# A change to a kernel

A Trainium2 kernel in raw Bass for eight cores. Each change is traced through the code before it is run; then its result is given, and at the end why.

## The inputs

From the reference program:

~~~python
kernel_name = 'mk_prb_d1_jaxref_1024_4d715f'
def setup_inputs(seed: int = 0):
    np.random.seed(seed)
    _w = jnp.asarray
    def _L0_attn_setup():
        import jax, jax.numpy as jnp
        import numpy as np
        NUM_HEADS = 16
        EPS = 1e-05
        key = jax.random.key(seed)
        ks = jax.random.split(key, 9)
        B, S, D = (2, 2048, 1024)
        s = 1.0 / np.sqrt(D)
        return {'x': jax.random.normal(ks[0], (B, S, D), dtype=jnp.float32), 'Wq': jax.random.uniform(ks[1], (D, D), jnp.float32, -s, s), 'bq': jax.random.uniform(ks[2], (D,), jnp.float32, -s, s), 'Wk': jax.random.uniform(ks[3], (D, D), jnp.float32, -s, s), 'bk': jax.random.uniform(ks[4], (D,), jnp.float32, -s, s), 'Wv': jax.random.uniform(ks[5], (D, D), jnp.float32, -s, s), 'bv': jax.random.uniform(ks[6], (D,), jnp.float32, -s, s), 'Wo': jax.random.uniform(ks[7], (D, D), jnp.float32, -s, s), 'bo': jax.random.uniform(ks[8], (D,), jnp.float32, -s, s)}
    _L0_attn_in = _L0_attn_setup()
    def _L0_ffn_setup():
        import jax, jax.numpy as jnp
        import numpy as np
        LN_EPS = 1e-12
        key = jax.random.key(seed)
        ks = jax.random.split(key, 8)
        B, S, H, I, E = (4, 2048, 1024, 4096, 8)
        sH = 1.0 / np.sqrt(H)
        sI = 1.0 / np.sqrt(I)
        return {'hidden_states': jax.random.normal(ks[0], (B, S, H), dtype=jnp.float32), 'Wr': jax.random.uniform(ks[1], (E, H), jnp.float32, -sH, sH), 'W1': jax.random.uniform(ks[2], (E, H, I), jnp.float32, -sH, sH), 'b1': jax.random.uniform(ks[3], (E, I), jnp.float32, -sH, sH), 'Wo': jax.random.uniform(ks[4], (I, H), jnp.float32, -sI, sI), 'bo': jax.random.uniform(ks[5], (H,), jnp.float32, -sI, sI), 'gamma': jnp.ones((H,), jnp.float32), 'beta': jnp.zeros((H,), jnp.float32)}
    _L0_ffn_in = _L0_ffn_setup()
    _d = {
        "L0_attn_x": _L0_attn_in["x"],
        "L0_attn_Wq": _L0_attn_in["Wq"],
        "L0_attn_bq": _L0_attn_in["bq"],
        "L0_attn_Wk": _L0_attn_in["Wk"],
        "L0_attn_bk": _L0_attn_in["bk"],
        "L0_attn_Wv": _L0_attn_in["Wv"],
        "L0_attn_bv": _L0_attn_in["bv"],
        "L0_attn_Wo": _L0_attn_in["Wo"],
        "L0_attn_bo": _L0_attn_in["bo"],
        "L0_ffn_Wr": _L0_ffn_in["Wr"],
        "L0_ffn_W1": _L0_ffn_in["W1"],
        "L0_ffn_b1": _L0_ffn_in["b1"],
        "L0_ffn_Wo": _L0_ffn_in["Wo"],
        "L0_ffn_bo": _L0_ffn_in["bo"],
        "L0_ffn_gamma": _L0_ffn_in["gamma"],
        "L0_ffn_beta": _L0_ffn_in["beta"],
    }
    _x0 = _d["L0_attn_x"]
    _d["L0_attn_x"] = jax.random.normal(jax.random.fold_in(jax.random.key(seed), 1), (4, 4096, 1024), dtype=_x0.dtype)
    del _x0
    return _d
~~~

## The kernel

This version passes the check below. Parts that the changes do not touch are left out, as marked.

~~~python
import numpy as np
import ml_dtypes
from contextlib import ExitStack
import concourse.bass as bass
import concourse.mybir as mybir
from concourse.bass_utils import run_bass_kernel_spmd
F32 = mybir.dt.float32
BF16 = mybir.dt.bfloat16
I32 = mybir.dt.int32
AF = mybir.ActivationFunctionType
ALU = mybir.AluOpType
AX = mybir.AxisListType.X
BF = ml_dtypes.bfloat16
D = 1024
S = 4096
T = 2048
NE = 8
NP = 8
CAPS = [296, 288, 284, 272, 264, 260, 256, 256]
BASE = [sum(CAPS[:r]) for r in range(NE + 1)]
NSLOT = BASE[NE]
NBLK = NSLOT // 128
NPASS = 8
XA = [(0, 296, 584)[r % 3] for r in range(NE)]
XR = 868
HR = 768
EPS1 = 1e-5
EPS3 = 1e-12
def groups_first():
    out = []
    for k in range(3):
        out.append([("Q", k), ("K", k), ("K", 4 + k), ("V", k), ("NQ", k), ("NK", k),
                    ("V", 4 + k), ("NK", 4 + k)])
    out.append([("Q", 3), ("K", 3), ("K", 7), ("NQ", 3), ("NK", 3), ("NK", 7), ("V", 3), ("V", 7)])
    return out
def groups_fill(g):
    out = [("Q", i) for i in range(4)] + [("K", i) for i in range(8)]
    out += [("V", 0), ("V", 1), ("NQ", 0), ("NQ", 1), ("NK", 0), ("NK", 1), ("V", 2), ("V", 3)]
    out += [("NK", 2), ("NK", 3)] + [("V", i) for i in range(4, 8)]
    if g == 1:
        out.append(("RT", 0))
    return out
def twos_fill(g):
    seq = groups_fill(g)
    return [tuple(seq[i:i + 2]) for i in range(0, len(seq), 2)]
def n_units(kind):
    return 8 if kind in ("Q", "K", "V") else 1
def base_of(g):
    return 0 if g == 0 else 32 + 26 * (g - 1) + (1 if g >= 2 else 0)
def index_of(g):
    seq = [x for blk in groups_first() for x in blk] if g == 0 else groups_fill(g)
    return {key: base_of(g) + i for i, key in enumerate(seq)}
TILE0 = "33730" "33334" "0" "333322" "333322" "0" "22222222"
TILE1 = "33730" "3333433334" "0" "3333433334" "0" "33334"
TILE2 = "33730" "3333433334" "0" "220" "000" "220" "3322222"
TILE3 = "33730" "220" "3333433334" "0" "333322333322" "0"
STEPS = TILE0 + TILE1 + TILE2 + TILE3
STEPS0 = "33334" + TILE0[5:] + TILE1 + TILE2 + "33730" "220" "3333433334" "0" "3333433334" "0" "22"
def fill_plan(g):
    plan, r = [[] for _ in range(128)], 0
    table = STEPS if g else STEPS0
    for two in twos_fill(g + 1):
        for phase in range(2):
            h = 0
            while h < 2 * n_units(two[0][0]):
                take = int(table[r])
                while take > 0:
                    both = h % 2 == 0 and take >= 2
                    plan[r].append((two, phase, h // 2, 2 if both else h % 2))
                    h += 2 if both else 1
                    take -= 2 if both else 1
                r += 1
            assert h == 2 * n_units(two[0][0])
        assert r == 128 or table[r] == "0", r
        r += 1
    return plan
def build():
    nc = bass.Bass("TRN2", target_bir_lowering=False)
    x_h = nc.dram_tensor("xseq", [S, D], F32, kind="ExternalInput").ap()
    wq_h = nc.dram_tensor("wq_c", [NP, 128, 1024], F32, kind="ExternalInput").ap()
    wk_h = nc.dram_tensor("wk_c", [NP, 128, 1024], F32, kind="ExternalInput").ap()
    wv_h = nc.dram_tensor("wv_c", [NP, 128, 1024], F32, kind="ExternalInput").ap()
    wo_h = nc.dram_tensor("wo_c", [128, 8 * 1024], F32, kind="ExternalInput").ap()
    sm_h = nc.dram_tensor("small_c", [128, 24], F32, kind="ExternalInput").ap()
    b1_h = nc.dram_tensor("b1_c", [NE * 128, 32], F32, kind="ExternalInput").ap()
    wr_h = nc.dram_tensor("wr_c", [128, 256], F32, kind="ExternalInput").ap()
    w1_h = nc.dram_tensor("w1_c", [NE * 16, 128, 2048], F32, kind="ExternalInput").ap()
    wo2_h = nc.dram_tensor("wo2_c", [16, 128, 2048], F32, kind="ExternalInput").ap()
    bo_h = nc.dram_tensor("bo_b", [128, D], F32, kind="ExternalInput").ap()
    bo2_h = nc.dram_tensor("bo2_b", [128, D], F32, kind="ExternalInput").ap()
    ga_h = nc.dram_tensor("ga_b", [128, D], F32, kind="ExternalInput").ap()
    be_h = nc.dram_tensor("be_b", [128, D], F32, kind="ExternalInput").ap()
    y_h = nc.dram_tensor("y", [T, D], F32, kind="ExternalOutput").ap()
    xn_scr = nc.dram_tensor("xn_scr", [T, D], BF16, kind="Internal").ap()
    res_scr = nc.dram_tensor("res_scr", [T, D], F32, kind="Internal").ap()
    w1bf = nc.dram_tensor("w1bf", [NE * 16 * 128, 2048], BF16, kind="Internal").ap()
    wo2bf = nc.dram_tensor("wo2bf", [16, 128, 2048], BF16, kind="Internal").ap()
    cf = np.zeros((128, 161), dtype=np.float32)
    cf[:, 0:128] = np.eye(128)
    cf[:, 128:136] = 8.0 - np.arange(8)
    cf[:, 136:144] = np.array(BASE[:NE]) - 1.0
    cf[:, 153:161] = CAPS
    cf[:, 144] = np.arange(128)
    for e in range(8):
        cf[e::32, 145 + e] = 1.0
    iota_c = nc.inline_tensor(np.ascontiguousarray(np.broadcast_to(np.arange(128, dtype=np.float32), (128, 128))),
                              name="iota_c").ap()
    cf_c = nc.inline_tensor(cf, name="cf_c").ap()
    cb = np.zeros((128, 384), dtype=BF)
    cb[:, 0:128] = np.eye(128)
    cb[:64, 128:192] = 1
    cb[64:, 192:256] = 1
    cb[:, 256:384] = np.triu(np.ones((128, 128)))
    cb_c = nc.inline_tensor(cb, name="cb_c").ap()
    ctx = ExitStack()
    with ctx:
        E = ctx.enter_context
        def sb(stack, name, cols, dt):
            return stack.enter_context(nc.sbuf_tensor(name, [128, cols], dt))
        constf = sb(ctx, "constf", 161, F32)
        constb = sb(ctx, "constb", 384, BF16)
        small = sb(ctx, "small", 24, F32)
        b1s = sb(ctx, "b1s", 256, F32)
        idf, w8, bcol = constf[:, 0:128], constf[:, 128:136], constf[:, 136:144]
        ccol = constf[:, 153:161]
        iota, rowid = constf[:, 0:128], constf[:, 144:145]
        idb, bones, up = constb[:, 0:128], constb[:, 128:256], constb[:, 256:384]
        four = constf[:, 145:153]
        bqs, bks, bvs = small[:, 0:8], small[:, 8:16], small[:, 16:24]
        tiny = sb(ctx, "tiny", 125, F32)
        used = [0]
        def part(cols):
            used[0] += cols
            return tiny[:, used[0] - cols:used[0]]
        epsA = part(1)
        epsC = part(1)
        bn = [part(12) for j in range(2)]
        mv = [part(2) for j in range(2)]
        sd = [part(1) for j in range(2)]
        rs = [part(1) for j in range(2)]
        nmr = [part(1) for j in range(2)]
        mvp = [part(4) for j in range(2)]
        sdp = [part(2) for j in range(2)]
        rsp = [part(2) for j in range(2)]
        nmp = [part(2) for j in range(2)]
        bnx = part(12)
        mvx = part(2)
        rsx = [part(1) for j in range(2)]
        nmx = [part(1) for j in range(2)]
        nta = part(1)
        ntb = part(1)
        mx = part(12)
        mq = part(1)
        mk = part(1)
        msw = part(1)
        msi = sb(ctx, "msi", 1, I32)
        negm = [part(1) for j in range(2)]
        srow = part(16)
        sblk = part(16)
        npi = sb(ctx, "npi", 1, I32)
        widx = sb(ctx, "widx", NE * 16, I32)
        bidx = sb(ctx, "bidx", NE, I32)
        idxg = sb(ctx, "idxg", NBLK, I32)
        idxs = sb(ctx, "idxs", NBLK, I32)
        st_x = ExitStack()
        xnT = sb(st_x, "xnT", 8 * S, BF16)
        st_x.close()
        wo2 = sb(ctx, "wo2", 32 * 1024, BF16)
        st_a = ExitStack()
        O_u = sb(st_a, "O_u", 16 * 1024, BF16)
        wo = sb(st_a, "wo", 8 * 1024, BF16)
        st_a.close()
        st_a = ExitStack()
        xtf = [sb(st_a, f"xtf{j}", D, F32) for j in range(2)]
        st_a.close()
        st_a = ExitStack()
        xe = [sb(st_a, f"xe{j}", D, BF16) for j in range(3)]
        xeT = sb(st_a, "xeT", 7168, BF16)
        xb = [sb(st_a, f"xb{j}", D, F32) for j in range(3)]
        rb = [sb(st_a, f"rb{j}", D, F32) for j in range(2)]
        gas = sb(st_a, "gas", D, F32)
        bes = sb(st_a, "bes", D, F32)
        st_a.close()
        st_a = ExitStack()
        oneR2 = sb(st_a, "oneR2", 2048, BF16)
        oneB2 = sb(st_a, "oneB2", 16 * 3 * NBLK, BF16)
        lsum2 = sb(st_a, "lsum2", 3 * NBLK, F32)
        ltok2 = sb(st_a, "ltok2", NBLK, F32)
        lout2 = sb(st_a, "lout2", NBLK, F32)
        st_a.close()
        E(nc.sbuf_tensor("ow_region", [128, 24 * 1024], BF16))
        st_w = ExitStack()
        stAB = sb(st_w, "stAB", 1024, F32)
        stA, stB = stAB[:, 0:512], stAB[:, 512:1024]
        lsb = [stA[:, j * 128:(j + 1) * 128] for j in range(2)]
        wrt = stB[:, 0:256]
        sums = sb(st_w, "sums", 512, F32)
        rec = sb(st_w, "rec", 512, F32)
        ones = sb(st_w, "ones", 128, BF16)
        smask = sb(st_w, "smask", 128, F32)
        lg = sb(st_w, "lg", 128, F32)
        lm = sb(st_w, "lm", 16, F32)
        eq = sb(st_w, "eq", 128, F32)
        oh = sb(st_w, "oh", 128, BF16)
        pc = sb(st_w, "pc", 256, F32)
        cum = sb(st_w, "cum", 128, F32)
        rk = sb(st_w, "rk", 128, F32)
        rsel = sb(st_w, "rsel", 16, F32)
        dsel = sb(st_w, "dsel", 16, F32)
        cnp = sb(st_w, "cnp", 8, F32)
        ckey = sb(st_w, "ckey", 8, F32)
        crank = sb(st_w, "crank", 8, F32)
        cpass = sb(st_w, "cpass", 8, F32)
        cbase = sb(st_w, "cbase", 8, F32)
        ccap = sb(st_w, "ccap", 8, F32)
        cperm = sb(st_w, "cperm", 8, F32)
        pair = sb(st_w, "pair", 64, F32)
        pmat = sb(st_w, "pmat", 64, F32)
        jump = sb(st_w, "jump", 16, F32)
        ctok = sb(st_w, "ctok", 16, F32)
        st_w.close()
        st_w = ExitStack()
        sb(st_w, "upto_rec", 2048, F32)
        oneR = sb(st_w, "oneR", 2048, BF16)
        oneB = sb(st_w, "oneB", 16 * 3 * NBLK, BF16)
        lsum = sb(st_w, "lsum", 3 * NBLK, F32)
        ltok = sb(st_w, "ltok", NBLK, F32)
        lout = sb(st_w, "lout", NBLK, F32)
        P6 = sb(st_w, "P6", 1024, BF16)
        st_w.close()
        w1r = [sb(ctx, f"w1r{j}", 2048, BF16) for j in range(4)]
        st_b = ExitStack()
        KT = [None, None]
        QT = [None, None]
        V = [None, None]
        KT[0] = sb(st_b, "KT0", S, BF16)
        QT[0] = sb(st_b, "QT0", T, BF16)
        V[0] = sb(st_b, "V0", 32 * 192, BF16)
        wqkv = [sb(st_b, f"wqkv{j}", 3072, BF16) for j in range(2)]
        sqq = sb(st_b, "sqq", 2048, BF16)
        st_c = ExitStack()
        KT[1] = sb(st_c, "KT1", S, BF16)
        QT[1] = sb(st_c, "QT1", T, BF16)
        V[1] = sb(st_c, "V1", 32 * 192, BF16)
        P = [sb(st_c, f"P{j}", 1024, BF16) for j in range(6)] + [P6]
        st_c.close()
        st_c = ExitStack()
        xnf = [sb(st_c, f"xnf{j}", D, F32) for j in range(2)]
        xnb = [sb(st_c, f"xnb{j}", D, BF16) for j in range(2)]
        xt = [sb(st_c, f"xt{j}", D, F32) for j in range(6)]
        st_c.close()
        st_b.close()
        st_b = ExitStack()
        rt = [None] * 16
        for j in range(7, 16):
            rt[j] = sb(st_b, f"rt{j}", D, F32)
        bos = sb(st_b, "bos", D, F32)
        for j in (5, 6, 4, 0, 1, 2, 3):
            rt[j] = sb(st_b, f"rt{j}", D, F32)
        st_b.close()
        st_b = ExitStack()
        hT = sb(st_b, "hT", 32 * HR, BF16)
        bo2s = sb(st_b, "bo2s", D, F32)
        w1r += [sb(st_b, f"w1r{j}", 2048, BF16) for j in range(4, 8)]
        xg = [sb(st_b, f"xg{j}", D, F32) for j in range(2)]
        st_b.close()
        def ps(stack, name, cols, dt):
            return stack.enter_context(nc.psum_tensor(name, [128, cols], dt))
        pa = ExitStack()
        sc = [ps(pa, f"sc{j}", 1024, F32) for j in range(2)]
        accAB = ps(pa, "accAB", 1024, F32)
        acc = [accAB[:, 0:512], accAB[:, 512:1024]]
        fbAB = ps(pa, "fbAB", 1024, F32)
        fb = [fbAB[:, 0:512], fbAB[:, 512:1024]]
        pa.close()
        pa = ExitStack()
        tp1 = [ps(pa, f"tp1_{j}", 1024, F32) for j in range(2)]
        pb = ps(pa, "pb", 1024, BF16)
        lgp = ps(pa, "lgp", 512, F32)
        pa.close()
        pa = ExitStack()
        yp = [ps(pa, f"yp{j}", 1024, F32) for j in range(2)]
        zp = [ps(pa, f"zp{j}", 512, F32) for j in range(2)]
        xp = [ps(pa, f"xp{j}", 1024, BF16) for j in range(2)]
        pa.close()
        def sem(name):
            return E(nc.semaphore(name))
        s_sm = sem("s_sm")
        s_wr = sem("s_wr")
        s_cst = sem("s_cst")
        s_bos = sem("s_bos")
        s_ms = sem("s_ms")
        s_xl = [sem(f"s_xl{j}") for j in range(6)]
        s_st = sem("s_st")
        s_sq = sem("s_sq")
        s_nm = sem("s_nm")
        s_np = sem("s_np")
        s_to = sem("s_to")
        s_tp = sem("s_tp")
        s_xf = sem("s_xf")
        s_xo = sem("s_xo")
        s_xp = sem("s_xp")
        s_rp = sem("s_rp")
        s_rc = sem("s_rc")
        s_rt = sem("s_rt")
        s_nr = sem("s_nr")
        s_xns = [sem(f"s_xns{j}") for j in range(2)]
        s_w = [sem(f"s_w{j}") for j in range(2)]
        s_F = sem("s_F")
        s_E = sem("s_E")
        s_E0 = sem("s_E0")
        s_sqr = sem("s_sqr")
        s_ng = sem("s_ng")
        s_S = sem("s_S")
        s_P = sem("s_P")
        s_X = sem("s_X")
        s_H = sem("s_H")
        s_V = sem("s_V")
        s_cp = sem("s_cp")
        s_O = sem("s_O")
        s_d = sem("s_d")
        s_lg = sem("s_lg")
        s_oh = sem("s_oh")
        s_dst = sem("s_dst")
        s_ix = sem("s_ix")
        s_b1 = sem("s_b1")
        s_io = sem("s_io")
        s_li = sem("s_li")
        s_lp = sem("s_lp")
        s_wo = sem("s_wo")
        s_w1c = [sem(f"s_w1c{j}") for j in range(4)]
        s_wo2c = sem("s_wo2c")
        s_wo2 = sem("s_wo2")
        s_op = sem("s_op")
        s_ob = sem("s_ob")
        s_rl = sem("s_rl")
        s_os = sem("s_os")
        s_osq = sem("s_osq")
        s_or = sem("s_or")
        s_oa = sem("s_oa")
        s_rs = [sem(f"s_rs{j}") for j in range(3)]
        s_gb = sem("s_gb")
        f_li = sem("f_li")
        f_lp = sem("f_lp")
        f_ix = sem("f_ix")
        f_g = [sem(f"f_g{j}") for j in range(3)]
        f_T = sem("f_T")
        f_X = sem("f_X")
        f_w = [sem(f"f_w{j}") for j in range(8)]
        f_Z = sem("f_Z")
        f_G = sem("f_G")
        f_Y = sem("f_Y")
        f_Ye = sem("f_Ye")
        f_x = sem("f_x")
        f_xa = sem("f_xa")
        f_be = sem("f_be")
        f_rb = [sem(f"f_rb{j}") for j in range(2)]
        f_xg = [sem(f"f_xg{j}") for j in range(2)]
        f_vs = sem("f_vs")
        f_sq = sem("f_sq")
        f_o = sem("f_o")
        f_sc = [sem(f"f_sc{j}") for j in range(3)]
        f_all = [f_li, f_lp, f_ix, *f_g, f_T, f_X, *f_w, f_Z, f_G, f_Y, f_Ye, f_x, f_xa, f_be, *f_rb, *f_xg,
                 f_vs, f_sq, f_o, *f_sc]
        b_in = sem("b_in")
        b_go = sem("b_go")
        b_out = sem("b_out")
        idx = [index_of(g) for g in range(NP)]
        plans = [fill_plan(g) for g in range(NP - 1)]
        n_groups = base_of(NP)
        pos_last = {g: max(idx[g].values()) for g in range(NP)}
        out_ve, out_se, n_ve, n_se = {}, {}, 0, 0
        for g in range(NP):
            for key, f in sorted(idx[g].items(), key=lambda kv: kv[1]):
                if g == 0 and key[0] in ("Q", "K"):
                    n_se += 1
                    out_se[f] = n_se
                else:
                    if g == 0 or (f - base_of(g)) % 2 == 0:
                        n_ve += 1
                    out_ve[f] = n_ve
        done_at = []
        for g in range(NP - 1):
            at = {}
            for n in range(128):
                for two, phase, u, part in plans[g][n]:
                    if (phase, u) == (1, n_units(two[0][0]) - 1) and part:
                        at.setdefault(n, []).append(two)
            done_at.append(at)
        def squares_upto(g, key):
            kind, i = key
            if g == 0:
                return 3 * (i % 4) + (1 if kind == "NQ" else 2 if i < 4 else 3)
            return 12 + 3 * (g - 1) + (1 if kind == "NQ" else 2 if i < 2 else 3)
        def square_slot(g, key):
            kind, i = key
            if g == 0:
                return 0 if kind == "NQ" else 1 if i < 4 else 2
            return i % 2
        def blocks_of_step(e):
            return list(range(BASE[e - 1] // 128, BASE[e] // 128)) if e >= 1 else []
        def loads_of_step(e):
            if e + 1 >= NE:
                return []
            return list(range(-(-BASE[e + 1] // 128), -(-BASE[e + 2] // 128)))
        def experts_upto(b):
            return next(e for e in range(1, NE + 1) if BASE[e] >= 128 * (b + 1))
        def pe_times():
            at, now = {("T", b): 0.0 for b in range(3)}, 0.0
            for e in range(NE):
                outs = [(b, oc) for b in blocks_of_step(e) for oc in range(32)]
                for ic in range(32):
                    now += CAPS[e] / 300
                    at["Z", e * 32 + ic] = now
                    if ic % 8 == 4 and ic // 8 >= 1 and ic // 8 - 1 < len(loads_of_step(e)):
                        now += 0.5
                        at["T", loads_of_step(e)[ic // 8 - 1]] = now
                    for b, oc in outs[ic * len(outs) // 32:(ic + 1) * len(outs) // 32]:
                        now += 0.43
                        if oc == 31:
                            at["Y", b] = now
            for b in blocks_of_step(NE):
                now += 13.8
                at["Y", b] = now
            return at
        def pool_order():
            at = pe_times()
            todo = [(at["Z", 2 * (k - 8) + 1], ("W", k)) for k in range(8, NE * 16)]
            todo += [(at["T", b - 3] + 1.0, ("XE", b)) for b in range(3, NBLK)]
            todo += [(at["Y", b - 3] + 7.0 if b >= 3 else at["Y", 0] - 12.0 - 8.0 * (2 - b), ("X", b))
                     for b in range(NBLK)]
            todo += [(at["Y", b] + 11.0, ("SC", b)) for b in range(NBLK)]
            todo += [(at["Y", b - 2] + 11.1 if b >= 2 else at["Y", 0] - 27.0 + 8.0 * b, ("RES", b))
                     for b in range(NBLK)]
            return [what for _, what in sorted(todo, key=lambda x: x[0])]
        block = E(nc.Block())
        def meet(eng):
            eng.sem_inc(b_in, 1)
            eng.wait_ge(b_go, 1)
            eng.sem_inc(b_out, 1)
        @block.sync
        def _(sy):
            for i in range(32):
                row = (i // 2) * 128 + (T if i % 2 else 0)
                if i >= 6:
                    sy.wait_ge(s_np if i % 2 else s_nm, i // 2 - 2)
                sy.dma_start(out=xt[i % 6][:, :], in_=x_h[row:row + 128, :]).then_inc(s_xl[i % 6], 16)
            sy.wait_ge(s_to, 16)
            sy.dma_start(out=iota, in_=iota_c[:, :]).then_inc(s_io, 16)
            sy.wait_ge(s_F, n_groups)
            sy.dma_start(out=bos[:, :], in_=bo_h[:, :]).then_inc(s_bos, 16)
            sy.wait_ge(s_wo2c, 16 * 16)
            for c in range(16):
                sy.wait_ge(s_P, 128 * (NP - 1) + 6 * c + 1)
                sy.dma_start(out=wo2[:, c * 2048:(c + 1) * 2048], in_=wo2bf[c]).then_inc(s_wo2, 16)
            for tt in range(16):
# ... lines 457 to 465 left out
        def gp_gather_xe(ge, b):
            if b >= 3:
                ge.wait_ge(f_T, b - 2)
            ge.indirect_dma_start(
                out=xe[b % 3][:, :], out_offset=None, in_=xn_scr[:, :],
                in_offset=bass.IndirectOffsetOnAxis(idxg[:, b:b + 1], 0)).then_inc(f_g[b % 3], 16)
        def gp_gather_x(ge, b):
            if b >= 2:
                ge.wait_ge(f_xa, b - 1)
            ge.indirect_dma_start(
                out=xg[b % 2][:, :], out_offset=None, in_=x_h[0:T, :],
                in_offset=bass.IndirectOffsetOnAxis(idxg[:, b:b + 1], 0)).then_inc(f_xg[b % 2], 16)
        def gp_gather_res(ge, b):
            if b >= 2:
                ge.wait_ge(f_o, b - 1)
            ge.indirect_dma_start(
                out=rb[b % 2][:, :], out_offset=None, in_=res_scr[:, :],
                in_offset=bass.IndirectOffsetOnAxis(idxg[:, b:b + 1], 0)).then_inc(f_rb[b % 2], 16)
        def gp_scatter(ge, b):
            ge.wait_ge(f_o, b + 1)
            ge.indirect_dma_start(
                out=y_h[:, :], out_offset=bass.IndirectOffsetOnAxis(idxs[:, b:b + 1], 0),
                in_=xb[b % 3][:, :], in_offset=None,
                bounds_check=T - 1, oob_is_err=False).then_inc(f_sc[b % 3], 16)
        def gp_weights(ge, k):
            if k >= 8:
                ge.wait_ge(f_Z, 2 * (k - 8) + 2)
            ge.indirect_dma_start(
                out=w1r[k % 8][:, :], out_offset=None, in_=w1bf[:, :],
                in_offset=bass.IndirectOffsetOnAxis(widx[:, k:k + 1], 0)).then_inc(f_w[k % 8], 16)
# ... lines 496 to 512 left out
            def load_w(g):
                ge.dma_start(out=wqkv[g % 2][:, 0:1024], in_=wq_h[g]).then_inc(s_w[g % 2], 16)
                ge.dma_start(out=wqkv[g % 2][:, 1024:2048], in_=wk_h[g]).then_inc(s_w[g % 2], 16)
                ge.dma_start(out=wqkv[g % 2][:, 2048:3072], in_=wv_h[g]).then_inc(s_w[g % 2], 16)
# ... lines 517 to 534 left out
            def cast_w1(k):
                if k >= 4:
                    ge.wait_ge(s_w1c[k % 4], 16 * (k // 4))
                ge.dma_start(out=w1bf[k * 128:(k + 1) * 128, :], in_=w1_h[k]).then_inc(s_w1c[k % 4], 16)
# ... lines 539 to 596 left out
        def te_block_in(te, b):
            te.wait_ge(f_g[b % 3], 16 * (b // 3 + 1))
            if b >= 2:
                te.wait_ge(f_X, b - 1)
            for kc in range(8):
                ins = te.transpose(xp[b % 2][:, kc * 128:(kc + 1) * 128],
                                   xe[b % 3][:, kc * 128:(kc + 1) * 128], idb[:, :])
            ins.then_inc(f_T, 1)
# ... lines 605 to 620 left out
        def te_out(te, b, ic):
            if ic == 0:
                te.wait_ge(f_G, 32 * experts_upto(b))
                if b >= 2:
                    te.wait_ge(f_Ye, b - 1)
            lo = ic * HR + (b * 128) % HR
            for hb in range(2):
                ins = te.matmul(yp[b % 2][:, hb * 512:(hb + 1) * 512], hT[:, lo:lo + 128],
                                wo2[:, ic * 1024 + hb * 512:ic * 1024 + (hb + 1) * 512],
                                start=(ic == 0), stop=(ic == 31))
            if ic == 31:
                ins.then_inc(f_Y, 1)
# ... lines 633 to 657 left out
        def _(te):
# ... lines 659 to 728 left out
                        elif kind == "RT":
                            m = ones if k else up
                            ins = te.matmul(fb[b][:, k * 128:(k + 1) * 128], m[r0:r1, :], oh[r0:r1, :],
                                            start=(phase == 0 and k == 0), stop=(phase == 1 and k == 1),
                                            skip_group_check=True)
                        else:
                            sl = square_slot(g, (kind, i))
                            ins = te.matmul(fb[b][:, lo:hi], bones[r0:r1, :], sqq[r0:r1, sl * 512 + lo:sl * 512 + hi],
                                            start=(phase == 0 and part != 1), stop=(phase == 1 and last),
                                            skip_group_check=True)
                        if last and phase == 1 and k == inner[-1]:
                            ins.then_inc(s_F, 1)
                if last and phase == 0:
                    ins.then_inc(s_H, 1)
                    halves[0] += 1
            te.wait_ge(s_cst, 16 * 2)
            first = groups_first()
            def router(t):
                if t == 0:
                    te.wait_ge(s_wr, 16)
                else:
                    te.wait_ge(s_rc, t)
                    te.matmul(lgp[:, 256 + (t - 1) * 8:256 + t * 8], lsb[(t - 1) % 2], four,
                              start=True, stop=True).then_inc(s_rt, 1)
                if t == 16:
                    return
                te.wait_ge(s_xf, t + 1)
                for kc in range(8):
                    q = kc % 4
                    ins = te.matmul(lgp[32 * q:32 * q + 32, 0:128], wrt[:, kc * 32:(kc + 1) * 32],
                                    xtf[t % 2][:, kc * 128:(kc + 1) * 128],
                                    start=(kc < 4), stop=(kc >= 4))
                ins.then_inc(s_rp, 1)
            def project(key):
                for u in range(n_units(key[0])):
                    unit(key, u)
            for i in range(19):
                todo = []
                if i >= 7:
                    k, j = divmod(i - 7, 4)
                    todo = first[k][2 * j:2 * j + 2]
                    if j == 0:
                        te.wait_ge(s_w[0], 48)
                        te.wait_ge(s_xo, 4 * k + 4)
                        te.wait_ge(s_xp, 4 * k + 4)
                t = i - 1
                if 0 <= t < 16:
                    te.wait_ge(s_nm, t + 1)
                    if t >= 2:
                        te.wait_ge(s_xf, t - 1)
                    for kc in range(8):
                        ins = te.transpose(tp1[t % 2][:, kc * 128:(kc + 1) * 128],
                                           xnf[t % 2][:, kc * 128:(kc + 1) * 128], idf[:, :])
                    ins.then_inc(s_to, 1)
                if 0 <= i - 3 < 16:
                    router(i - 3)
                for key in todo[:1]:
                    project(key)
                if 0 <= t < 16:
                    te.wait_ge(s_np, t + 1)
                    if t >= 1:
                        te.wait_ge(s_xp, t)
                    for kc in range(8):
                        ins = te.transpose(pb[:, kc * 128:(kc + 1) * 128],
                                           xnb[t % 2][:, kc * 128:(kc + 1) * 128], idb[:, :])
                    ins.then_inc(s_tp, 1)
                for key in todo[1:]:
                    project(key)
            te.wait_ge(s_xo, 16)
            te.wait_ge(s_xp, 16)
            router(16)
            for key in first[3][:6]:
                project(key)
            seen = [-1]
            def copied(f):
                if f > seen[0]:
                    if f in out_ve:
                        te.wait_ge(s_E, out_ve[f])
                    else:
                        te.wait_ge(s_E0, out_se[f])
                    seen[0] = f
            def scores(n):
                g, r = divmod(n, 128)
                qt, c = divmod(r, 32)
                copied(idx[g][("Q", qt)])
                copied(idx[g][("K", c // 4)])
                if n >= 2:
                    te.wait_ge(s_P, n - 1)
                for h in range(2):
                    ins = te.matmul(sc[n % 2][:, h * 512:(h + 1) * 512],
                                    KT[g % 2][h * 64:(h + 1) * 64, c * 128:(c + 1) * 128],
                                    QT[g % 2][h * 64:(h + 1) * 64, qt * 512:(qt + 1) * 512],
                                    start=True, stop=True)
                ins.then_inc(s_S, 1)
            def values(n, rows, h, x):
                c = n % 32
                lo = rows * 64
                first = rows == 0 if h == x else rows == 1
                return te.matmul(acc[h][:, :],
                                 V[(n // 128) % 2][lo:lo + 64, c * 192 + h * 64:c * 192 + h * 64 + 128],
                                 P[n % 7][lo:lo + 64, h * 512:(h + 1) * 512],
                                 start=(c == 0 and first), stop=(c == 31 and not first))
            def lists(k):
                if k == 0:
                    te.wait_ge(s_li, 1)
                    te.wait_ge(s_E, n_ve)
                for tt in range(4 * k, 4 * k + 4):
                    for h in range(2):
                        ins = te.matmul(fb[h][:, 0:3 * NBLK],
                                        oneR[h * 64:h * 64 + 64, tt * 128:(tt + 1) * 128],
                                        oneB[h * 64:h * 64 + 64, tt * 3 * NBLK:(tt + 1) * 3 * NBLK],
                                        start=(tt == 0), stop=(tt == 15))
                if k == 3:
                    ins.then_inc(s_lp, 1)
            te.wait_ge(s_xf, 16)
            te.wait_ge(s_ms, 5)
            scores(0)
            scores(1)
            for key in first[3][6:]:
                project(key)
            def fill(g, r):
                if g < NP - 1:
                    for two, phase, u, part in plans[g][r]:
                        step(g + 1, two, phase, u, part)
            def ready(a):
                te.wait_ge(s_P, a + 2)
                copied(idx[a // 128][("V", (a % 32) // 4)])
                if a == 0:
                    te.wait_ge(s_lg, 1)
            for p in range(513):
                n = 2 * p
                a = n - 2
                g, r = divmod(n, 128)
                x = (p + 1) % 2
                if r == 0 and g < NP - 1:
                    te.wait_ge(s_w[(g + 1) % 2], 48 * ((g + 1) // 2 + 1))
                if a > 0 and a % 32 == 0:
                    scores(n + 2)
                    fill(g, r)
                    scores(n + 3)
                    fill(g, r + 1)
                    te.wait_ge(s_cp, a // 32)
                    ready(a)
                    values(a, 0, x, x)
                    values(a, 1, 1 - x, x)
                    values(a + 1, 0, x, x)
                    values(a + 1, 1, 1 - x, x).then_inc(s_X, 1)
                    scores(n + 4)
                    te.wait_ge(s_X, p)
                    values(a, 0, 1 - x, x)
                    values(a, 1, x, x)
                    values(a + 1, 0, 1 - x, x)
                    values(a + 1, 1, x, x).then_inc(s_V, 1)
                elif a > 2 and a % 32 == 2:
                    ready(a)
                    values(a, 0, x, x)
                    values(a, 1, 1 - x, x)
                    values(a + 1, 0, x, x)
                    values(a + 1, 1, 1 - x, x).then_inc(s_X, 1)
                    scores(n + 3)
                    fill(g, r)
                    te.wait_ge(s_X, p)
                    values(a, 0, 1 - x, x)
                    values(a, 1, x, x)
                    values(a + 1, 0, 1 - x, x)
                    values(a + 1, 1, x, x).then_inc(s_V, 1)
                    fill(g, r + 1)
                else:
                    if n + 2 < 1024:
                        scores(n + 2)
                    if a >= 0:
                        ready(a)
                        values(a, 0, x, x)
                        values(a, 1, 1 - x, x)
                        values(a + 1, 0, x, x)
                        values(a + 1, 1, 1 - x, x).then_inc(s_X, 1)
                    fill(g, r)
                    if n + 3 < 1024:
                        scores(n + 3)
                    if a >= 0:
                        te.wait_ge(s_X, p)
                        values(a, 0, 1 - x, x)
                        values(a, 1, x, x)
                        values(a + 1, 0, 1 - x, x)
                        values(a + 1, 1, x, x).then_inc(s_V, 1)
                    fill(g, r + 1)
                if g == NP - 1 and 40 <= r < 48:
                    lists((r - 40) // 2)
            te.wait_ge(s_wo, 16 * 4)
            te.wait_ge(s_E, n_ve)
            te.wait_ge(s_cp, 32)
            for tt in range(16):
                te.wait_ge(s_O, 29 + tt // 4)
                if tt >= 2:
                    te.wait_ge(s_ob, tt - 1)
                else:
                    te.wait_ge(s_P, 1024)
                for g in range(8):
                    for hb in range(2):
                        ins = te.matmul(yp[tt % 2][:, hb * 512:(hb + 1) * 512],
                                        O_u[:, tt * 1024 + g * 128:tt * 1024 + (g + 1) * 128],
                                        wo[:, g * 1024 + hb * 512:g * 1024 + (hb + 1) * 512],
                                        start=(g == 0), stop=(g == 7))
                ins.then_inc(s_op, 1)
                if 10 <= tt < 13:
                    te_block_in(te, tt - 10)
            n = te.value_load(npi[0:1, 0:1])
            te.wait_ge(s_wo2, 16 * 16)
            te_ffn(te, True)
            with te.If(n > 1):
                with te.Fori(1, n) as _p:
                    meet(te)
                    te.wait_ge(f_li, 1)
                    for tt in range(16):
                        ins = te.matmul(zp[0][:, 0:3 * NBLK], oneR2[:, tt * 128:(tt + 1) * 128],
                                        oneB2[:, tt * 3 * NBLK:(tt + 1) * 3 * NBLK],
                                        start=(tt == 0), stop=(tt == 15))
                    ins.then_inc(f_lp, 1)
                    for b in range(3):
                        te_block_in(te, b)
                    te_ffn(te, False)
        def se_block_in(se, b):
            se.wait_ge(f_T, b + 1)
            view = xeT[:, 0:8 * XR].rearrange("p (k r) -> p k r", r=XR)
            src = xp[b % 2][:, :].rearrange("p (k r) -> p k r", r=128)
            e = next(r for r in range(NE) if BASE[r + 1] > 128 * b)
            lo = XA[e] + 128 * b - BASE[e]
            n = min(128, BASE[e + 1] - 128 * b)
            if n < 128:
                se.activation(out=view[:, :, XA[e + 1]:XA[e + 1] + 128 - n], in_=src[:, :, n:128], func=AF.Copy)
            se.activation(out=view[:, :, lo:lo + n], in_=src[:, :, 0:n], func=AF.Copy).then_inc(f_X, 1)
        def se_gelu(se, e, ic):
            z = e * 32 + ic
            se.wait_ge(f_Z, z + 1)
            lo, cap = BASE[e] % HR, CAPS[e]
            n = min(cap, HR - lo)
            bias = b1s[:, e * 32 + ic:e * 32 + ic + 1]
            if n < cap:
                se.activation(out=hT[:, ic * HR:ic * HR + cap - n], in_=zp[z % 2][:, n:cap],
                              func=AF.Gelu, bias=bias)
            se.activation(out=hT[:, ic * HR + lo:ic * HR + lo + n], in_=zp[z % 2][:, 0:n],
                          func=AF.Gelu, bias=bias).then_inc(f_G, 1)
        def se_ffn(se, first):
            for e in range(NE):
                ins_b = loads_of_step(e)
                for ic in range(32):
                    if first and e == 0 and ic == 0:
                        se.wait_ge(s_b1, 16 * NE)
                        se.wait_ge(s_rs[0], 16 * 5)
                        se.wait_ge(s_rs[1], 16 * 7)
                    if first and e == 0 and ic == 13:
                        se.wait_ge(s_rs[2], 16 * 4)
                    se_gelu(se, e, ic)
                    if ic % 8 == 4 and ic // 8 >= 1 and ic // 8 - 1 < len(ins_b):
                        se_block_in(se, ins_b[ic // 8 - 1])
            for k in range(3):
                j = (NBLK - 3 + k) % 2
                se.wait_ge(f_vs, k + 1)
                se.activation(out=sd[j][:, :], in_=mv[j][:, 1:2], func=AF.Sqrt,
                              bias=epsC[:, :]).then_inc(f_sq, 1)
        @block.scalar
        def _(se):
            for dst, src in [(constf, cf_c), (constb, cb_c)]:
                se.dma_start(out=dst[:, :], in_=src[:, :]).then_inc(s_cst, 16)
            se.dma_start(out=small[:, :], in_=sm_h[:, :]).then_inc(s_sm, 16)
            se.dma_start(out=wrt, in_=wr_h[:, :]).then_inc(s_wr, 16)
            xview = xnT[:, :].rearrange("p (k r) -> p k r", r=S)
            first = groups_first()
            def project(key):
                kind, i = key
                if kind not in ("Q", "K"):
                    return
                f = idx[0][key]
                dst, bias = (QT[0], bqs[:, 0:1]) if kind == "Q" else (KT[0], bks[:, 0:1])
                slot = 0 if kind == "Q" else 1 if i < 4 else 2
                se.wait_ge(s_F, f + 1)
                if i % 4 >= 1:
                    se.wait_ge(s_F, idx[0][{0: ("NQ", i - 1), 1: ("NK", i - 1), 2: ("NK", i - 1)}[slot]] + 1)
                se.activation(out=sqq[:, slot * 512:(slot + 1) * 512], in_=fb[f % 2][:, :],
                              func=AF.Square, bias=bias).then_inc(s_sqr, 1)
                se.activation(out=dst[:, i * 512:(i + 1) * 512], in_=fb[f % 2][:, :],
                              func=AF.Identity, bias=bias).then_inc(s_E0, 1)
            for i in range(20):
                t = i - 1
                if 0 <= t < 16:
                    se.wait_ge(s_nr, t + 1)
                    if t >= 2:
                        se.wait_ge(s_to, t - 1)
                        se.wait_ge(s_xns[t % 2], 16 * (t // 2))
                    se.activation(out=xnf[t % 2][:, :], in_=xt[(2 * t) % 6][:, :], func=AF.Identity,
                                  bias=nmp[t % 2][:, 0:1], scale=rsp[t % 2][:, 0:1]).then_inc(s_nm, 1)
                if i >= 8:
                    k, j = divmod(i - 8, 4)
                    for key in first[k][2 * j:2 * j + 2]:
                        project(key)
                t = i - 2
                if 0 <= t < 16:
                    se.wait_ge(s_tp, t + 1)
                    se.activation(out=xview[:, :, T + t * 128:T + (t + 1) * 128],
                                  in_=pb[:, :].rearrange("p (k r) -> p k r", r=128),
                                  func=AF.Copy).then_inc(s_xp, 1)
                t = i - 3
                if 0 <= t < 16:
                    se.wait_ge(s_xf, t + 1)
                    se.activation(out=xview[:, :, t * 128:(t + 1) * 128],
                                  in_=xtf[t % 2][:, :].rearrange("p (k r) -> p k r", r=128),
                                  func=AF.Copy).then_inc(s_xo, 1)
                if i < 16:
                    se.wait_ge(s_st, i + 1)
                    se.activation(out=sdp[i % 2][:, :],
                                  in_=mvp[i % 2][:, :].rearrange("p (k s) -> p k s", s=2)[:, :, 1],
                                  func=AF.Sqrt, bias=epsA[:, :]).then_inc(s_sq, 1)
            for key in first[3]:
                project(key)
            se.wait_ge(s_np, 16)
            for n in range(1024):
                g = n // 128
                if n % 128 == 0:
                    se.wait_ge(s_ng, g + 1)
                if n >= 7 and n % 2 == 1:
                    se.wait_ge(s_V, (n - 7) // 2 + 1)
# ... lines 1050 to 1052 left out
            def o_apply(tt):
                se.wait_ge(s_or, tt + 1)
                se.activation(out=rt[tt][:, :], in_=rt[tt][:, :], func=AF.Identity,
                              bias=nmr[tt % 2][:, :], scale=rs[tt % 2][:, :]).then_inc(s_oa, 1)
# ... lines 1057 to 1077 left out
        def ve_onehot(ve, link, R, B):
            for tt in range(16):
                ve.tensor_scalar(out=R[:, tt * 128:(tt + 1) * 128], in0=iota, scalar1=srow[:, tt:tt + 1],
                                 scalar2=None, op0=ALU.is_equal)
            b4 = B[:, :].rearrange("p (t k b) -> p t k b", k=3, b=NBLK)
            link(ve.tensor_tensor(out=b4[:, :, 0, :], in0=sblk[:, :].unsqueeze(2).to_broadcast([128, 16, NBLK]),
                                  in1=iota[:, 0:NBLK].unsqueeze(1).to_broadcast([128, 16, NBLK]),
                                  op=ALU.is_equal))
            ve.tensor_scalar(out=b4[:, :, 1, :], in0=b4[:, :, 0, :], scalar1=rowid, scalar2=None, op0=ALU.mult)
            return ve.tensor_tensor(out=b4[:, :, 2, :], in0=b4[:, :, 0, :],
                                    in1=iota[:, 0:16].unsqueeze(2).to_broadcast([128, 16, NBLK]), op=ALU.mult)
        def ve_lists(ve, link, total, tok, out):
            link(ve.scalar_tensor_tensor(out=tok[:, :], in0=total[:, 2 * NBLK:3 * NBLK], scalar=128.0,
                                         in1=total[:, NBLK:2 * NBLK], op0=ALU.mult, op1=ALU.add))
            link(ve.scalar_tensor_tensor(out=out[:, :], in0=total[:, 0:NBLK], scalar=-float(T), in1=tok[:, :],
                                         op0=ALU.mult, op1=ALU.add))
            link(ve.tensor_scalar(out=idxs[:, :], in0=out[:, :], scalar1=float(T), scalar2=None, op0=ALU.add))
            ve.tensor_copy(out=idxg[:, :], in_=tok[:, :]).then_inc(f_ix, 1)
        def ve_rsqrt(ve, link, out, var):
            link(ve.tensor_scalar(out=out[:, :].bitcast(I32), in0=var[:, :].bitcast(I32),
                                  scalar1=-0.5, scalar2=1597463007.0, op0=ALU.mult, op1=ALU.add))
            for _ in range(3):
                link(ve.scalar_tensor_tensor(out=nta[:, :], in0=out[:, :], scalar=var[:, :],
                                             in1=out[:, :], op0=ALU.mult, op1=ALU.mult))
                link(ve.tensor_scalar(out=ntb[:, :], in0=nta[:, :], scalar1=-0.5, scalar2=1.5,
                                      op0=ALU.mult, op1=ALU.add))
                link(ve.tensor_tensor(out=out[:, :], in0=out[:, :], in1=ntb[:, :], op=ALU.mult))
# ... lines 1105 to 1163 left out
            def link(ins):
                ins.then_inc(s_d, 1)
                chain[0] += 1
                ve.wait_ge(s_d, chain[0])
# ... lines 1168 to 1189 left out
            def square(src, lo, hi):
                half = (hi - lo) // 2
                link(ve.tensor_tensor(out=sqq[:, 0:hi - lo], in0=src[:, lo:hi], in1=src[:, lo:hi], op=ALU.mult))
                ve.tensor_tensor(out=sqq[:, 0:half], in0=sqq[:, 0:half], in1=sqq[:, half:hi - lo],
                                 op=ALU.max).then_inc(s_sqr, 1)
# ... lines 1195 to 1216 left out
            def prologue(key):
                if key[0] not in ("Q", "K"):
                    copy_out(0, (key,))
# ... lines 1220 to 1288 left out
            def by_rank(v):
                return v.unsqueeze(2).to_broadcast([128, 8, 8])
            def by_expert(v):
                return v.unsqueeze(1).to_broadcast([128, 8, 8])
            def by_token(v):
                return v.unsqueeze(2).to_broadcast([128, 8, 16])
# ... lines 1295 to 1366 left out
            def drain(q):
                ve.wait_ge(s_V, 16 * (q + 1))
                if q >= 1:
                    ve.wait_ge(s_O, q)
                ve.tensor_copy(out=stAB[:, :], in_=accAB[:, :]).then_inc(s_cp, 1)
# ... lines 1372 to 1438 left out
            def o_add(tt):
                ve.wait_ge(s_op, tt + 1)
                ve.tensor_tensor(out=rt[tt][:, :], in0=yp[tt % 2][:, :], in1=bos[:, :],
                                 op=ALU.add).then_inc(s_ob, 1)
            def o_scale(tt):
                ve.wait_ge(s_osq, tt + 1)
                if tt >= 2:
                    ve.wait_ge(s_oa, tt - 1)
                link(ve.reciprocal(out=rs[tt % 2][:, :], in_=sd[tt % 2][:, :]))
                ve.scalar_tensor_tensor(out=nmr[tt % 2][:, :], in0=mv[tt % 2][:, 0:1], scalar=-1.0,
                                        in1=rs[tt % 2][:, :], op0=ALU.mult, op1=ALU.mult).then_inc(s_or, 1)
# ... lines 1450 to 1485 left out
_NC_CACHE = {}
def _get_nc():
    if "nc" not in _NC_CACHE:
        _NC_CACHE["nc"] = build()
    return _NC_CACHE["nc"]
# ... lines 1491 to 1503 left out
    def qkv_lay(W):
        return np.ascontiguousarray(
            W.reshape(8, 128, 8, 128).transpose(2, 1, 0, 3).reshape(8, 128, 1024))
    def per_partition(b):
        return np.ascontiguousarray(f(b, dtype=np.float32).reshape(8, 128).T)
    def rows(b):
        return np.ascontiguousarray(np.broadcast_to(f(b, dtype=np.float32).reshape(1, D), (128, D)))
# ... lines 1511 to 1546 left out
~~~

## The check

Each version is built for the chip and then run in the instruction-level simulator with its race detector on. The run must end, and the outputs must be finite and agree with the reference within bounds. A version can fail by a data race, a semaphore race, a deadlock, NaN or inf, wrong values, a read of memory that it has not written, or a refusal by the build. The simulator fills memory that was never written with NaN and refuses most reads of bytes that still belong to an earlier tile. The race detector takes semaphore waits and drains, with what follows from them, as order. Queue order serves between TensorE's matmuls and transposes, except in the row-tile case below; on another engine it does not order a compute instruction's write after an earlier compute instruction's read, whatever the distance. It also counts as data races, when nothing orders them, two engines on one PSUM bank and 32-partition quadrant, reads included; two matmuls from different row tiles of one tiling mode into one bank and quadrant; and two Pool instructions in which different Q7 cores both read or both write the same 16 partitions, the cores being counted from each operand's start partition. A wait on an engine's compute instruction covers its earlier compute instructions. Most reads of SBUF or PSUM bytes last written under another tensor's name are refused, padding included.

## Change 1, to the kernel above

~~~diff
--- before.py
+++ after.py
@@ -313,7 +313,6 @@
         s_ng = sem("s_ng")
         s_S = sem("s_S")
         s_P = sem("s_P")
-        s_X = sem("s_X")
         s_H = sem("s_H")
         s_V = sem("s_V")
         s_cp = sem("s_cp")
@@ -872,9 +871,8 @@
                     values(a, 0, x, x)
                     values(a, 1, 1 - x, x)
                     values(a + 1, 0, x, x)
-                    values(a + 1, 1, 1 - x, x).then_inc(s_X, 1)
+                    values(a + 1, 1, 1 - x, x)
                     scores(n + 4)
-                    te.wait_ge(s_X, p)
                     values(a, 0, 1 - x, x)
                     values(a, 1, x, x)
                     values(a + 1, 0, 1 - x, x)
@@ -884,10 +882,9 @@
                     values(a, 0, x, x)
                     values(a, 1, 1 - x, x)
                     values(a + 1, 0, x, x)
-                    values(a + 1, 1, 1 - x, x).then_inc(s_X, 1)
+                    values(a + 1, 1, 1 - x, x)
                     scores(n + 3)
                     fill(g, r)
-                    te.wait_ge(s_X, p)
                     values(a, 0, 1 - x, x)
                     values(a, 1, x, x)
                     values(a + 1, 0, 1 - x, x)
@@ -901,12 +898,11 @@
                         values(a, 0, x, x)
                         values(a, 1, 1 - x, x)
                         values(a + 1, 0, x, x)
-                        values(a + 1, 1, 1 - x, x).then_inc(s_X, 1)
+                        values(a + 1, 1, 1 - x, x)
                     fill(g, r)
                     if n + 3 < 1024:
                         scores(n + 3)
                     if a >= 0:
-                        te.wait_ge(s_X, p)
                         values(a, 0, 1 - x, x)
                         values(a, 1, x, x)
                         values(a + 1, 0, 1 - x, x)
~~~

### Trace

1. Hunks in order.
 - Hunk 1 drops the semaphore `s_X`.
 - Hunk 2 (branch `a > 0 and a % 32 == 0`) drops the increment on the fourth `values` matmul and `te.wait_ge(s_X, p)` after `scores(n + 4)`.
 - Hunk 3 (branch `a % 32 == 2`) drops the same pair around `scores(n + 3)` and `fill(g, r)`.
 - Hunk 4 (general branch) drops the same pair around `fill(g, r)` and `scores(n + 3)`.
 - Touched: PSUM `acc[0]` and `acc[1]`, written by TensorE. No shape, index or buffer changes.

2. Counts. Previously every p from 1 to 512 gave one increment and one wait for p. All printed increments and waits of `s_X` go together, so no printed wait is left without its increment. Whether left-out lines name `s_X` cannot be told.

3. What each `values` matmul occupies. `lo = rows * 64`, and the operands are `V[...][lo:lo + 64, ...]` with 128 columns and `P[n % 7][lo:lo + 64, ...]` with 512 columns. The contraction is 64 rows, starting at partition 0 or 64: two row tiles of one tiling mode. The output `acc[h][:, :]` is 128 partitions by 512 fp32, which is 2 KiB: one whole bank in all four quadrants.

4. First trip, p=1: n=2, a=0, x=0.
 - First half: `values(0,0,0)` sends rows 0-63 to `acc[0]`; `values(0,1,1)` sends rows 64-127 to `acc[1]`; `values(1,0,0)` and `values(1,1,1)` repeat that.
 - Second half: `values(0,0,1)` sends rows 0-63 to `acc[1]`; `values(0,1,0)` sends rows 64-127 to `acc[0]`; likewise for chunk 1.
 - So `acc[0]` goes from the lower row tile to the upper one at the half boundary, and `acc[1]` goes the other way. The removed wait stood exactly there.

5. Does queue order close the boundary? The Trainium skill's PSUM page says different row tiles cannot access one PSUM bank at the same time and that software must ensure the synchronization; it measured collisions or silently wrong sums. The check likewise exempts row tiles from queue order. Queue order does not close it.

6. Does a wait inside `scores` close it? At p=1, `scores(5)` waits for `s_P` at 4, the activation of score step 3. Scores 3 was issued at p=0 by `scores(n + 3)`, before the first-half `values`. A wait that reaches back to scores 3 covers TensorE work up to scores 3 only. `copied` waits on `s_E` or `s_E0`, for outputs of earlier projection groups; at p=1 group 0's Q and K were projected before the loop. Neither covers the first half.

7. Could `fill` carry a wait? `step` and `unit` are partly left out. Printed, `s_H` is incremented at the end of a phase 0, and each table entry holds one phase. A phase 0 ending in an even r has its phase 1 in the next `fill`, after the second half; one ending in an odd r put its increment before the current first half. Independently, `if g < NP - 1` makes `fill` empty for g=7, so those trips need no unseen line.

8. Middle trip in g=7, p=460: n=920, a=918, r=24, x=1. `a % 32` is 22, so the general branch runs. First half: rows 0-63 to `acc[1]`, rows 64-127 to `acc[0]`. Then `fill` does nothing, and `scores(923)` waits for `s_P` at 922, the activation of score step 921, whose scores were issued at p=459. Second half: rows 64-127 to `acc[1]`. Nothing orders the two. `copied` asks for outputs no later than g=7's projections, finished before this trip.

9. Last trip, p=512: n=1024, a=1022, x=1. `n + 3 < 1024` is false, g is 8, and `fill` is empty. The two halves are adjacent, with no wait at all between them.

10. Boundary between trips: p=1 ends with rows 64-127 on `acc[0]`; p=2 has x=1 and on `acc[0]` begins with `values(a,1,0)`, again rows 64-127. The flip of x keeps the tile the same, so that boundary needs no wait. The drain waits on `s_V`, still incremented by the last matmul; that boundary is unaltered.

11. Forecast: same-bank writes from two row tiles, unordered on every schedule, certain in g=7 and at the last trip and on printed lines already at p=1. Nothing in the diff blocks progress or the build. The race detector should report a data race on `accAB`.

Verdict before the run: it fails with a data race (chance of passing: 3 in 100).

### Result

The version failed with a data race.

~~~text
PsumBankConflict: PSUM bank conflict (core 0): PE WRITE(accAB) and the earlier PE WRITE(accAB) both use PSUM bank 5, partitions 0-31, and nothing orders them: the earlier instruction is PE instruction #786 and engine PE is only synchronized with PE instructions through #776. PSUM collision: two Tensor Engine matmuls from different row tiles (stationary operands at SBUF partitions 64 and 0, tiling mode 64x128) write the same PSUM bank quadrant (partitions 0-127 and 0-127) without ordering. The PE array runs different row tiles of one tiling mode concurrently; on trn2 this is NRT error 1004 (PSUM_COLLISION) at 4 or more fp32 columns per matmul and silently wrong sums at 1-2 columns.
Prior Instruction I-2928 :  PE Matmult out=[dt.float32@accAB_set+512:[[1024, 128], [1, 512]]] in=[dt.bfloat16@P1_set+66048:[[1024, 64], [1, 512]], dt.bfloat16@V0_set+393472:[[6144, 64], [1, 128]]] start_tensor_calc=False stop_tensor_calc=False tile_size=(64, 128) tile_position=(64, 0) 
Current Instruction I-2936 :  PE Matmult out=[dt.float32@accAB_set+512:[[1024, 128], [1, 512]]] in=[dt.bfloat16@P0_set+512:[[1024, 64], [1, 512]], dt.bfloat16@V0_set+64:[[6144, 64], [1, 128]]] start_tensor_calc=False stop_tensor_calc=False tile_size=(64, 128) tile_position=(0, 0) 
~~~

## Trying a fix

Step 4 of the trace found this: PE #786 is the upper row tile (position 64, V0, P1) on acc[1], bank 5; the current matmul is the lower tile (P0) opening the second half. PE is synchronized only through #776. One full 128-row tile per chunk and head removes the switch.

~~~diff
--- before.py
+++ after.py
@@ -820,12 +820,10 @@
                                     start=True, stop=True)
                 ins.then_inc(s_S, 1)
-            def values(n, rows, h, x):
+            def values(n, h):
                 c = n % 32
-                lo = rows * 64
-                first = rows == 0 if h == x else rows == 1
                 return te.matmul(acc[h][:, :],
-                                 V[(n // 128) % 2][lo:lo + 64, c * 192 + h * 64:c * 192 + h * 64 + 128],
-                                 P[n % 7][lo:lo + 64, h * 512:(h + 1) * 512],
-                                 start=(c == 0 and first), stop=(c == 31 and not first))
+                                 V[(n // 128) % 2][:, c * 192 + h * 64:c * 192 + h * 64 + 128],
+                                 P[n % 7][:, h * 512:(h + 1) * 512],
+                                 start=(c == 0), stop=(c == 31))
             def lists(k):
                 if k == 0:
@@ -859,5 +857,4 @@
                 a = n - 2
                 g, r = divmod(n, 128)
-                x = (p + 1) % 2
                 if r == 0 and g < NP - 1:
                     te.wait_ge(s_w[(g + 1) % 2], 48 * ((g + 1) // 2 + 1))
@@ -869,25 +866,17 @@
                     te.wait_ge(s_cp, a // 32)
                     ready(a)
-                    values(a, 0, x, x)
-                    values(a, 1, 1 - x, x)
-                    values(a + 1, 0, x, x)
-                    values(a + 1, 1, 1 - x, x)
+                    values(a, 0)
+                    values(a, 1)
                     scores(n + 4)
-                    values(a, 0, 1 - x, x)
-                    values(a, 1, x, x)
-                    values(a + 1, 0, 1 - x, x)
-                    values(a + 1, 1, x, x).then_inc(s_V, 1)
+                    values(a + 1, 0)
+                    values(a + 1, 1).then_inc(s_V, 1)
                 elif a > 2 and a % 32 == 2:
                     ready(a)
-                    values(a, 0, x, x)
-                    values(a, 1, 1 - x, x)
-                    values(a + 1, 0, x, x)
-                    values(a + 1, 1, 1 - x, x)
+                    values(a, 0)
+                    values(a, 1)
                     scores(n + 3)
                     fill(g, r)
-                    values(a, 0, 1 - x, x)
-                    values(a, 1, x, x)
-                    values(a + 1, 0, 1 - x, x)
-                    values(a + 1, 1, x, x).then_inc(s_V, 1)
+                    values(a + 1, 0)
+                    values(a + 1, 1).then_inc(s_V, 1)
                     fill(g, r + 1)
                 else:
@@ -896,16 +885,12 @@
                     if a >= 0:
                         ready(a)
-                        values(a, 0, x, x)
-                        values(a, 1, 1 - x, x)
-                        values(a + 1, 0, x, x)
-                        values(a + 1, 1, 1 - x, x)
+                        values(a, 0)
+                        values(a, 1)
                     fill(g, r)
                     if n + 3 < 1024:
                         scores(n + 3)
                     if a >= 0:
-                        values(a, 0, 1 - x, x)
-                        values(a, 1, x, x)
-                        values(a + 1, 0, 1 - x, x)
-                        values(a + 1, 1, x, x).then_inc(s_V, 1)
+                        values(a + 1, 0)
+                        values(a + 1, 1).then_inc(s_V, 1)
                     fill(g, r + 1)
                 if g == NP - 1 and 40 <= r < 48:
~~~

Every value matmul now uses the same full row tile, so TensorE queue order covers both accumulator banks. Each bank starts once at c == 0 and stops once at c == 31; ready(a) covers both chunks, and s_V keeps its 512 increments. The remaining risk is that a left-out fill path relied on an s_X wait for its fb row tiles. The s_H counter makes that unlikely; rounding changes only slightly. Chance of passing: 88 in 100.

The patched version passed the check.

The pass confirms that the full-row matmuls on `acc` need no wait between halves, and that rounding stays within bounds; it was not run on a chip. The patch cures the fault and keeps `s_X` removed, but the value matmuls give up two row tiles working side by side on different banks. The forecast's worry about `fill` was a guess at left-out lines, and the run found no fault there. Restoring the pair in all three branches would order the row tiles too, but undo the change.

## Why change 1 failed

The Trainium skill's PSUM page gives the rule: different row tiles may not use one bank at the same time, and software must order them. Before the change, `te.wait_ge(s_X, p)` passed only once the first half had completed. A chip would be harmed too: the page measured error 1004 at four or more fp32 columns, and the failing matmuls write 512.

The trace in hindsight. Steps 4 to 6 decided it, and the reported pair is the p = 1 boundary that step 4 set out.

Step 7's placing of the phases holds for the printed plans. Where `a > 0 and a % 32 == 0`, both `fill(g, r)` and `fill(g, r + 1)` stand before the first half, but r is 2 modulo 32 there and neither `STEPS` nor `STEPS0` ends a phase 0 at such an r. No `fill` was between the halves in that branch either.

Step 7 left the waits in `step` and `unit` open. The message settles this for the failing version at p = 1. That run stopped there, so it does not test the g = 7 and p = 512 instances of steps 8 and 9. The patched version passes through all trips, but with one row tile on `acc`, so it does not test them either.

To carry over. When a semaphore that TensorE both increments and waits on is removed, check whether the matmuls on either side write one PSUM bank and quadrant from different row tiles of one tiling mode; if so, find another wait that reaches the earlier matmul, put an explicit drain between them, or give both the same row tile or different banks, because queue order does not serve across row tiles.
